# A change to a kernel

A Trainium2 kernel in Tile. Each change is traced through the code before it is run; then its result is given, and at the end why.

## The inputs

From the reference program:

~~~python
kernel_name = 'mk_hybrid_d1_jaxref_r4_7b71c8'
~~~

The reference program's inputs, by name, type and shape:

~~~text
L0_attn_a_x: float32 [8, 512, 256]
L0_attn_a_qkv_w: float32 [768, 256]
L0_attn_a_qkv_b: float32 [768]
L0_attn_a_out_w: float32 [256, 256]
L0_attn_a_out_b: float32 [256]
L0_attn_b_Wq: float32 [256, 256]
L0_attn_b_Wk: float32 [256, 256]
L0_attn_b_Wv: float32 [256, 256]
L0_attn_b_Wo: float32 [256, 256]
L0_ffn_Wq: float32 [256, 256]
L0_ffn_routers: float32 [255, 256]
L0_ffn_leaf_keys: float32 [256, 256]
L0_ffn_leaf_values: float32 [256, 256]
L0_ffn_Wout_w: float32 [256, 256]
L0_ffn_Wout_b: float32 [256]
~~~

## The kernel

This version passes the check below.

~~~python
from collections import deque
from contextlib import ExitStack
import numpy as np
import concourse.bass as bass
import concourse.tile as tile
from concourse import mybir
from concourse._compat import with_exitstack
from concourse.masks import make_causal_mask, make_identity
F32 = mybir.dt.float32
F32R = mybir.dt.float32r
AF = mybir.ActivationFunctionType
ALU = mybir.AluOpType
AX = mybir.AxisListType
PSUM = bass.MemoryType.PSUM
P = 128
B, S, D = 8, 512, 256
H, HD = 16, 16
NG, NJ = 4, 4
NT = S // P
NC = D // P
LEAVES = 256
NODES = LEAVES - 1
DEPTH = 8
EPS = 1e-5
MASKED = -1.0e30
LOWEST = -3.0e38
SCALE = 1.0 / HD**0.5
STEPS = NG * NT * 2
LEAD = 12
class Consts:
    pass
class Units:
    def __init__(self):
        self.now = 0
        self.queues = [[], [], []]
    def add(self, gen, kind="v", delay=0, rank=2):
        entry = [kind, self.now + delay, gen]
        self.queues[rank].append(entry)
        return entry
    def _advance(self, entry):
        said = next(entry[2], None)
        if said is None:
            entry[2] = None
            for queue in self.queues:
                queue[:] = [e for e in queue if e is not entry]
        else:
            entry[0], entry[1] = said[0], self.now + said[1]
    def pull(self, *kinds):
        for kind in kinds:
            for queue in self.queues:
                for entry in queue:
                    if entry[0] == kind and entry[1] <= self.now:
                        self._advance(entry)
                        return
    def finish(self, entry):
        while entry[2] is not None:
            self._advance(entry)
    def tick(self):
        self.now += 1
@with_exitstack
def hybrid_kernel(ctx, tc, x, a_qk, a_v, a_o, a_qk_b, a_v_b, a_o_b, b_q, b_k, b_v, b_o,
                  f_q, f_routers, f_values, f_out, f_out_b, cos, sin, leaf_scale, out):
    nc = tc.nc
    const = ctx.enter_context(tc.tile_pool(name="const", bufs=1))
    stream = ctx.enter_context(tc.tile_pool(name="stream", bufs=1))
    def load(ap, name, pool=const, tag=None):
        t = pool.tile([P, ap.shape[0] // P, ap.shape[1]], F32, tag=tag or name, name=name)
        nc.sync.dma_start(t, ap.rearrange("(c p) n -> p c n", p=P))
        return t
    def load_row(ap, name):
        t = const.tile([P, ap.shape[1]], F32, tag=name, name=name)
        nc.sync.dma_start(t, ap.to_broadcast([P, ap.shape[1]]))
        return t
    def load_as_is(ap, name):
        t = const.tile(list(ap.shape), F32, tag=name, name=name)
        nc.sync.dma_start(t, ap)
        return t
    xs = []
    def load_x(b):
        t = stream.tile([P, NT, D], F32, tag=f"x{b}", name=f"x{b}")
        nc.sync.dma_start(t, x[b].rearrange("(t p) d -> p t d", p=P))
        xs.append(t)
    ident = const.tile([P, P], F32, tag="ident", name="ident")
    make_identity(nc, ident)
    neg_half = const.tile([P, NT], F32, tag="neg_half", name="neg_half")
    nc.gpsimd.memset(neg_half, -0.5)
    ones = const.tile([P, P], F32R, tag="ones", name="ones")
    nc.vector.memset(ones.bitcast(F32), 1.0)
    ms = [const.tile([P, S], F32R, tag=f"m{i}", name=f"m{i}") for i in range(2)]
    for m in ms:
        nc.gpsimd.memset(m.bitcast(F32), 0.0)
    load_x(0)
    wa, wb = Consts(), Consts()
    qk = load(a_qk, "a_qk", tag="w_qk")
    wa.q, wa.k = qk[:, :, :D], qk[:, :, D:]
    wa.qk_b = load_as_is(a_qk_b, "a_qk_b")
    wa.v = load(a_v, "a_v", tag="w_v")
    load_x(1)
    wa.o = load(a_o, "a_o", tag="w_o")
    v_b = load_as_is(a_v_b, "a_v_b")
    out_b = load_row(a_o_b, "a_o_b")
    mask = const.tile([P, S], F32, tag="mask", name="mask")
    nc.gpsimd.memset(mask, 0.0)
    make_causal_mask(nc, mask[:, S - P :], MASKED)
    pool1 = ctx.enter_context(tc.tile_pool(name="w1", bufs=1))
    pool2 = ctx.enter_context(tc.tile_pool(name="w2", bufs=2))
    pool5 = ctx.enter_context(tc.tile_pool(name="w5", bufs=5))
    raws = [
        load(w, n, pool1, tag)
        for w, n, tag in ((f_q, "f_q", "lpT"), (f_routers, "f_routers", "th"),
                          (f_values, "f_values", "lp"), (f_out, "f_out", "out"))
    ]
    banks = ctx.enter_context(tc.tile_pool(name="banks", bufs=7, space=PSUM))
    dram = ctx.enter_context(tc.tile_pool(name="apart", bufs=2, space=bass.MemoryType.DRAM))
    ps_av = ctx.enter_context(tc.tile_pool(name="ps_av", bufs=1, space=PSUM))
    def bank(shape, name):
        return banks.tile(shape, F32, tag="ps", name=name)
    load_x(2)
    f_bias = load_row(f_out_b, "f_out_b")
    leaf_scale = load_as_is(leaf_scale, "leaf_scale")
    for b in range(3, B):
        load_x(b)
    cos = load(cos, "cos")[:, 0, :]
    sin = load(sin, "sin")[:, 0, :]
    vs, ks, qs, outs, avs, lesses = [], {}, {}, {}, {}, {}
    for i in range(2):
        v = pool1.tile([P, NT, H, HD, 2], F32, tag=f"v{i}", name=f"v{i}")
        nc.vector.memset(v, 1.0)
        vs.append(v)
    units = Units()
    wg = const.tile([P, NC, NODES], F32, tag="wg", name="wg")
    wl = const.tile([P, NC, D], F32, tag="wl", name="wl")
    def chains():
        for to, left, right in ((wg, raws[0], raws[1]), (wl, raws[2], raws[3])):
            n = to.shape[2]
            for m in range(NC):
                ps = bank([P, D], f"w{n}_{m}")
                for k in range(NC):
                    nc.tensor.matmul(
                        ps[:, :n], lhsT=left[:, k, m * P : (m + 1) * P], rhs=right[:, k, :],
                        start=k == 0, stop=k == NC - 1,
                    )
                if to is wl:
                    nc.vector.tensor_scalar(to[:, m, :], ps[:, :n], leaf_scale[:, m : m + 1], None, ALU.mult)
                else:
                    nc.scalar.copy(to[:, m, :], ps[:, :n])
                yield "big", 1
    def fold_bias():
        vb = pool1.tile([P, NC, P], F32, tag="vb", name="vb")
        for c in range(NC):
            nc.vector.tensor_copy(vb[:, c, :], v_b[:, c : c + 1].to_broadcast([P, P]))
        ps = bank([P, D], "vbo")
        for c in range(NC):
            nc.tensor.matmul(ps, lhsT=vb[:, c, :], rhs=wa.o[:, c, :], start=c == 0, stop=c == NC - 1)
        nc.vector.tensor_tensor(out_b, ps, out_b, ALU.add)
    def layer_norm(b, name, got):
        x = xs[b]
        stats = pool2.tile([P, NT, 6], F32, tag="ln_stats", name=f"ln_stats{name}")
        mv = pool2.tile([P, NT, 2], F32, tag="ln_mv", name=f"ln_mv{name}")
        for t in range(NT):
            nc.vector.bn_stats(stats[:, t, :], x[:, t, :])
            nc.vector.bn_aggr(mv[:, t, :], stats[:, t, :])
            if t == 1:
                yield "v", 0
        yield "g", 1
        less_mean = pool2.tile([P, NT], F32, tag="ln_less", name=f"ln_less{name}")
        nc.gpsimd.tensor_scalar(less_mean, mv[:, :, 0], -1.0, None, ALU.mult)
        rstd = pool2.tile([P, NT], F32, tag="ln_rstd", name=f"ln_rstd{name}")
        nc.gpsimd.tensor_scalar(rstd, mv[:, :, 1], EPS, None, ALU.add)
        nc.gpsimd.tensor_tensor(rstd, rstd, neg_half, ALU.pow)
        xn = pool2.tile([P, NT, D], F32, tag="xn", name=f"xn{name}")
        for t in range(NT):
            if t % 2 == 0:
                yield "g", 0
            nc.gpsimd.tensor_scalar(
                xn[:, t, :], x[:, t, :], less_mean[:, t : t + 1], rstd[:, t : t + 1], ALU.add, ALU.mult
            )
        got.append(xn)
    def add_bias(b, bias):
        for t in range(0, NT, 2):
            yield "g", 0
            part = xs[b][:, t : t + 2, :]
            nc.gpsimd.tensor_tensor(part, part, bias.unsqueeze(1).to_broadcast([P, 2, D]), ALU.add)
    def transposed(dst, src, c, name):
        ps = bank([P, NT, P], name)
        for t in range(NT):
            nc.tensor.transpose(ps[:, t, :], src[:, t, c * P : (c + 1) * P], ident)
        nc.scalar.copy(dst[:, c, :], ps.rearrange("p t q -> p (t q)"))
    def by_tokens(srcT, w, n, tt, name):
        ps = bank([P, 2, D], name)
        for i in range(2):
            t = 2 * tt + i
            for c in range(NC):
                nc.tensor.matmul(
                    ps[:, i, :n], lhsT=srcT[:, c, t * P : (t + 1) * P], rhs=w[:, c, :],
                    start=c == 0, stop=c == NC - 1,
                )
        return ps
    def halves(raw, hl, which, n, c):
        on = nc.vector if n >= B else nc.gpsimd
        on.tensor_tensor(hl[:, 1, :], raw, hl[:, 0, :].bitcast(F32), ALU.subtract)
        if n >= B:
            at, step, groups = 2 * c, 4, slice(0, NG)
        else:
            at, step, groups = 0, 2, slice(2 * c, 2 * c + 2)
        for half in range(2):
            src = hl.bitcast(F32)[:, half, :]
            if which:
                nc.sync.dma_start(ks[n].bitcast(F32)[at + half :: step, groups, :], src)
            else:
                nc.sync.dma_start(qs[n][0].bitcast(F32)[at + half :: step, groups, :], src)
                nc.sync.dma_start(qs[n][1].bitcast(F32)[at + 1 - half :: step, groups, :], src)
    def pre(n):
        causal, b = divmod(n, B)
        if n == B:
            wqk = const.tile([P, NC, 2 * D], F32, tag="w_qk", name="b_qk")
            for i, a in enumerate((b_q, b_k)):
                nc.sync.dma_start(wqk[:, :, D * i : D * (i + 1)], a.rearrange("(c p) n -> p c n", p=P))
            wb.q, wb.k = wqk[:, :, :D], wqk[:, :, D:]
            wb.v = load(b_v, "b_v", tag="w_v")
        w = wb if causal else wa
        got = []
        yield from layer_norm(b, f"n{n}", got)
        xn = got[0]
        xnT = pool2.tile([P, NC, S], F32, tag="xnT", name=f"xnT{n}")
        qs[n] = [pool2.tile([P, NG, S], F32R, tag=f"q{i}", name=f"q{i}_{n}") for i in range(2)]
        ks[n] = pool2.tile([P, NG, S], F32R, tag="k", name=f"k{n}")
        for c in range(NC):
            yield "small", 0 if c else 1
            transposed(xnT, xn, c, f"xt{n}_{c}")
        def values(tt):
            ps = by_tokens(xnT, w.v, D, tt, f"v{n}{tt}")
            for i in range(2):
                to = vs[n % 2][:, 2 * tt + i, :, :, 0]
                nc.scalar.copy(to, ps[:, i, :].rearrange("p (h d) -> p h d", h=H))
        for which in range(2):
            wt = (w.q, w.k)[which]
            raws, hls = [], []
            for c in range(NC):
                yield "big", 0 if c or which else 1
                ps = bank([P, S], f"qk{n}{which}{c}")
                for k in range(NC):
                    nc.tensor.matmul(
                        ps, lhsT=wt[:, k, c * P : (c + 1) * P], rhs=xnT[:, k, :],
                        start=k == 0, stop=k == NC - 1,
                    )
                hls.append(pool2.tile([P, 2, S], F32R, tag="hl", name=f"hl{n}{which}{c}"))
                if causal:
                    for i, table in enumerate((cos, sin) if c == 0 else (sin, cos)):
                        raws.append(pool1.tile([P, S], F32, tag=f"r{c}{i}", name=f"r{n}{which}{c}{i}"))
                        nc.vector.tensor_tensor(raws[-1], ps, table, ALU.mult)
                else:
                    raws.append(pool1.tile([P, S], F32, tag=f"r{which}{c}", name=f"r{n}{which}{c}"))
                    at = 2 * which + c
                    for to in (raws[c], hls[c][:, 0, :]):
                        nc.scalar.activation(to, ps, AF.Identity, bias=w.qk_b[:, at : at + 1])
            for c in range(NC):
                yield "g", 0 if c else 1
                if causal:
                    nc.gpsimd.tensor_tensor(raws[c], raws[c], raws[2 + c], (ALU.subtract, ALU.add)[c])
                else:
                    halves(raws[c], hls[c], which, n, c)
                if which == 0:
                    yield "big", 0
                    values(c)
            if causal:
                yield "g", 1
                for c in range(NC):
                    nc.scalar.copy(hls[c][:, 0, :], raws[c])
                for c in range(NC):
                    yield "v", 0 if c else 1
                    halves(raws[c], hls[c], which, n, c)
        if n == 0:
            fold_bias()
        if not causal:
            yield from add_bias(b, out_b)
    def passes(todo):
        for i in range(len(todo[0][1])):
            for ps, operands in todo:
                lhsT, rhs = operands[i]
                nc.tensor.matmul(ps, lhsT=lhsT, rhs=rhs, start=i == 0, stop=i == len(operands) - 1)
    def maxima(n, g, u):
        causal = n >= B
        qt = (u + LEAD // 2) % NT
        if u == 0:
            lesses[n, g] = pool2.tile([P, NJ, NT], F32, tag="most", name=f"most{n}_{g}")
        most = lesses[n, g]
        width = (qt + 1) * P if causal else S
        got, todo = [], []
        for j in range(NJ):
            ps = bank([P, S], f"mx{n}_{g}_{qt}_{j}")
            rows = slice(32 * j, 32 * j + 32)
            rhs = ks[n][rows, g, :width]
            todo.append((ps[:, :width], [(q[rows, g, qt * P : (qt + 1) * P], rhs) for q in qs[n]]))
            got.append((j, ps))
        passes(todo)
        for j, ps in got:
            at = most[:, j, qt : qt + 1]
            if causal:
                seen = pool1.tile([P, S], F32, tag="seen", name=f"seen{n}_{g}_{qt}_{j}")
                nc.vector.tensor_tensor_reduce(
                    out=seen[:, :width], in0=ps[:, :width], in1=mask[:, S - width :], scale=1.0,
                    scalar=LOWEST, op0=ALU.add, op1=ALU.max, accum_out=at,
                )
            else:
                nc.vector.tensor_reduce(at, ps, AX.X, ALU.max)
        if u == NT - 1:
            most = lesses.pop((n, g))
            less = pool2.tile([P, NJ, 2, NT], F32R, tag="less", name=f"less{n}_{g}")
            nc.vector.tensor_scalar(less[:, :, 0, :], most, -1.0, None, ALU.mult)
            nc.vector.scalar_tensor_tensor(
                less[:, :, 1, :], most, -1.0, less[:, :, 0, :].bitcast(F32), ALU.mult, ALU.subtract
            )
            units.add(put(n, g, less), "small", 2, rank=0)
    def put(n, g, less):
        ps = bank([2 * NJ * NT, P], f"lessT{n}_{g}")
        nc.tensor.transpose(ps, less.bitcast(F32).rearrange("p j h t -> p (j h t)"), ident)
        rows = pool2.tile([2 * NJ * NT, P], F32, tag="rows", name=f"rows{n}_{g}")
        nc.scalar.copy(rows, ps)
        nc.sync.dma_start(ms[g % 2].bitcast(F32)[:: HD, :], rows)
        return
        yield
    def scores(n, g, kt):
        first = kt * P if n >= B else 0
        got, todo = [], []
        for j in range(NJ):
            ps = bank([P, S], f"st{n}_{g}_{kt}_{j}")
            rows = slice(32 * j, 32 * j + 32)
            lhsT = ks[n][rows, g, kt * P : (kt + 1) * P]
            todo.append((ps[:, : S - first], [(lhsT, q[rows, g, first:]) for q in qs[n]]
                         + [(ones[rows, :], ms[g % 2][rows, first:])]))
            got.append(ps)
        passes(todo)
        pts = []
        for pair in range(2):
            pt = pool5.tile([P, 2, S], F32, tag="pt", name=f"pt{n}_{g}_{kt}_{pair}")
            for i, ps in enumerate(got[2 * pair : 2 * pair + 2]):
                nc.scalar.activation(pt[:, i, : S - first], ps[:, : S - first], AF.Exp, scale=SCALE)
            if n >= B:
                nc.gpsimd.affine_select(
                    out=pt[:, :, :P], in_=pt[:, :, :P], pattern=[[0, 2], [1, P]],
                    compare_op=ALU.is_ge, fill=0.0, base=0, channel_multiplier=-1,
                )
            pts.append(pt)
        return pts
    def weigh(n, g, kt, pts):
        if kt == 0:
            avs[n, g] = ps_av.tile([P, S], F32, tag="av", name=f"av{n}_{g}")
        av = avs[n, g]
        first = kt * P if n >= B else 0
        for j in range(NJ):
            nc.tensor.matmul(
                av[32 * j : 32 * j + 32, first:], lhsT=vs[n % 2][:, kt, g * NJ + j, :, :].rearrange("p d s -> p (d s)"),
                rhs=pts[j // 2][:, j % 2, : S - first], start=kt == 0, stop=kt == NT - 1,
            )
        if kt == NT - 1:
            o4 = pool1.tile([P, S], F32, tag="o4", name=f"o4{n}_{g}")
            nc.scalar.copy(o4, avs.pop((n, g)))
            if g == 0:
                outs[n] = (
                    pool2.tile([P, NC, S], F32, tag="out", name=f"out{n}"),
                    pool2.tile([P, NC, S // HD], F32, tag="few", name=f"few{n}"),
                )
            outT, few = outs[n]
            to, c = slice(g % 2 * 64, g % 2 * 64 + 64), g // 2
            nc.sync.dma_start(few[to, c, :], o4[1 :: 2 * HD, :])
            nc.sync.dma_start(outT[to, c, :], o4[::2, :])
            if g % 2:
                units.add(divide(n, c), "v", 3, rank=0)
    trees = {}
    def divide(n, c):
        outT, few = outs[n]
        inv = pool2.tile([P, S // HD], F32, tag="inv", name=f"inv{n}_{c}")
        nc.vector.reciprocal(inv, few[:, c, :])
        apart = dram.tile([H // NC, S], F32, tag="apart", name=f"apart{n}_{c}")
        nc.sync.dma_start(apart.rearrange("h (a r) -> (h a) r", a=HD), inv)
        den = pool1.tile([P, S], F32, tag="den", name=f"den{n}_{c}")
        nc.sync.dma_start(den, apart.unsqueeze(1).to_broadcast([H // NC, HD, S]))
        yield "g", 6
        nc.gpsimd.tensor_tensor(outT[:, c, :], outT[:, c, :], den, ALU.mult)
        if c == NC - 1:
            trees[n] = units.add(post(n), "big", 2)
    def add_to_x(b, ps, tt):
        part = xs[b][:, 2 * tt : 2 * tt + 2, :]
        nc.vector.tensor_tensor(part, ps, part, ALU.add)
    def post(n):
        causal, b = divmod(n, B)
        if n == B:
            wb.o = load(b_o, "b_o", tag="w_o")
        outT = outs.pop(n)[0]
        for tt in range(NT // 2):
            add_to_x(b, by_tokens(outT, (wb if causal else wa).o, D, tt, f"y{n}_{tt}"), tt)
            yield ("v", 1) if tt else ("big", 0)
        yield from tree(n, b)
    def tree(n, b):
        got = []
        yield from layer_norm(b, f"t{n}", got)
        xn = got[0]
        xnT = pool2.tile([P, NC, S], F32, tag="xnT", name=f"txnT{n}")
        for c in range(NC):
            yield "small", 0 if c else 1
            transposed(xnT, xn, c, f"txt{n}_{c}")
        th = pool1.tile([P, NT, LEAVES], F32, tag="th", name=f"th{n}")
        for tt in range(NT // 2):
            yield "big", 0 if tt else 1
            ps = by_tokens(xnT, wg, NODES, tt, f"z{n}_{tt}")
            nc.scalar.activation(
                th[:, 2 * tt : 2 * tt + 2, :NODES], ps[:, :, :NODES], AF.Tanh, scale=0.5
            )
        yield from add_bias(b, f_bias)
        lp = None
        for level in range(DEPTH):
            m = 1 << level
            new = pool1.tile([P, NT, 2 * m], F32, tag=f"lp{level % 2}" if level < DEPTH - 1 else "lp",
                             name=f"lp{n}_{level}")
            pairs = new.rearrange("p t (n s) -> p t n s", s=2)
            of_level = th[:, :, m - 1 : 2 * m - 1]
            for side, one in enumerate((-1.0, 1.0)):
                if level == DEPTH - 1 or (side == 0 and level in (0, 3, 5, 6)):
                    yield "v", 0
                if lp is None:
                    nc.vector.tensor_scalar(pairs[:, :, :, side], of_level, one, None, ALU.add)
                else:
                    nc.vector.scalar_tensor_tensor(
                        pairs[:, :, :, side], of_level, one, lp, ALU.add, ALU.mult
                    )
            lp = new
        lpT = pool1.tile([P, NC, S], F32, tag="lpT", name=f"lpT{n}")
        for c in range(NC):
            yield "small", 0 if c else 1
            transposed(lpT, lp, c, f"lt{n}_{c}")
        for tt in range(NT // 2):
            yield "big", 0 if tt else 1
            add_to_x(b, by_tokens(lpT, wl, D, tt, f"ty{n}_{tt}"), tt)
        if n >= B:
            nc.sync.dma_start(out[b].rearrange("(t p) d -> p t d", p=P), xs[b])
    def place(i):
        n, i = divmod(i, STEPS)
        g, i = divmod(i, 2 * NT)
        return n, g, i // 2
    total = 2 * B * STEPS
    pres = {0: units.add(pre(0), rank=1)}
    units.finish(pres.pop(0))
    pres[1] = units.add(pre(1), rank=1)
    units.add(chains(), "big", 2)
    waiting = deque()
    for i in range(-LEAD, total + 2):
        ahead = i + LEAD
        if ahead < total and ahead % STEPS == 0:
            n = ahead // STEPS
            if n in pres:
                units.finish(pres.pop(n))
            if 0 < n < 2 * B - 1:
                if n + 1 >= B:
                    units.finish(trees[n + 1 - B])
                pres[n + 1] = units.add(pre(n + 1), rank=1)
        if i % 2 == 0:
            if ahead < total:
                maxima(*place(ahead))
            units.pull("big", "small")
        else:
            if 0 <= i < total:
                waiting.append((*place(i), scores(*place(i))))
            if len(waiting) > 1 or (i >= total and waiting):
                weigh(*waiting.popleft())
            units.pull("small", "big") if i >= total else units.pull("small")
        units.pull("v")
        units.pull("g")
        units.tick()
    while any(units.queues):
        for kind in ("big", "small", "v", "g"):
            units.pull(kind)
        units.tick()
    in_program_order(tc)
def in_program_order(tc):
    last = {}
    order = mybir.DependencyInfo(mybir.DependencyClass.NoSync, mybir.DependencyReason.DATA)
    for ins in list(tc.nc.cur_bb.bb.instructions):
        if ins.engine in last:
            tc.add_manual_dep(ins, last[ins.engine].name, order, reason="in_program_order")
        last[ins.engine] = ins
def _layouts(inputs):
    get = lambda name: np.asarray(inputs["L0_" + name])
    by_head = np.arange(D).reshape(NG, NJ, HD)
    a_order = np.concatenate([by_head[2 * c : 2 * c + 2].transpose(1, 2, 0).reshape(-1) for c in (0, 1)])
    b_order = np.concatenate([by_head[:, :, s::2].transpose(1, 2, 0).reshape(-1) for s in (0, 1)])
    qkv_w, qkv_b = get("attn_a_qkv_w"), get("attn_a_qkv_b")
    arrays = {
        "x": get("attn_a_x"),
        "a_qk": np.concatenate([qkv_w[:D][a_order], qkv_w[D : 2 * D][a_order]]).T,
        "a_v": qkv_w[2 * D :].T,
        "a_o": get("attn_a_out_w").T,
        "a_qk_b": np.concatenate([qkv_b[:D][a_order], qkv_b[D : 2 * D][a_order]]).reshape(4, P).T,
        "a_v_b": qkv_b[2 * D :].reshape(NC, P).T,
        "a_o_b": get("attn_a_out_b").reshape(1, D),
        "b_q": get("attn_b_Wq")[b_order].T,
        "b_k": get("attn_b_Wk")[b_order].T,
        "b_v": get("attn_b_Wv").T,
        "b_o": get("attn_b_Wo").T,
        "f_q": get("ffn_Wq"),
        "f_routers": get("ffn_routers").T,
        "f_values": get("ffn_leaf_values").T,
        "f_out": get("ffn_Wout_w").T,
        "f_out_b": get("ffn_Wout_b").reshape(1, D),
    }
    rates = (10000.0 ** (-(2.0 * np.arange(HD // 2)) / HD)).astype(np.float32)
    angles = (np.arange(S, dtype=np.float32)[None, :] * rates[:, None]).astype(np.float64)
    rows = np.tile(np.repeat(np.arange(HD // 2), NG), NJ)
    arrays["cos"] = np.cos(angles).astype(np.float32)[rows]
    arrays["sin"] = np.sin(angles).astype(np.float32)[rows]
    lefts = DEPTH - np.array([bin(i).count("1") for i in range(LEAVES)])
    arrays["leaf_scale"] = ((-1.0) ** lefts * 0.5**DEPTH).astype(np.float32).reshape(NC, P).T
    return {name: np.ascontiguousarray(a) for name, a in arrays.items()}
def kernel(**inputs):
    import concourse.bacc as bacc
    from concourse.bass_utils import run_bass_kernel_spmd
    nc = bacc.Bacc("TRN2", target_bir_lowering=False, num_devices=1)
    arrays = _layouts(inputs)
    args = {
        name: nc.dram_tensor(name, a.shape, mybir.dt.from_np(a.dtype), kind="ExternalInput").ap()
        for name, a in arrays.items()
    }
    args["out"] = nc.dram_tensor("out", (B, S, D), F32, kind="ExternalOutput").ap()
    with tile.TileContext(nc) as tc:
        hybrid_kernel(tc, **args)
    r = run_bass_kernel_spmd(nc, [arrays], core_ids=[0])
    return r.results[0]["out"]
~~~

## The check

Each version is built for the chip and then run in the instruction-level simulator with its race detector on. The run must end, and the outputs must be finite and agree with the reference within bounds. A version can fail by a data race, a semaphore race, a deadlock, NaN or inf, wrong values, a read of memory that it has not written, or a refusal by the build. The simulator fills memory that was never written with NaN and refuses most reads of bytes that still belong to an earlier tile. Tile gives a tile its slot at its first write; tiles of one tag take their slots in the order in which the code first writes them, while other ready work may be reordered; a deadlock over slots is found when the kernel is built. The race detector takes semaphore waits and drains, with what follows from them, as order. Queue order serves between TensorE's matmuls and transposes, except in the row-tile case below; on another engine it does not order a compute instruction's write after an earlier compute instruction's read, whatever the distance. It also counts as data races, when nothing orders them, two engines on one PSUM bank and 32-partition quadrant, reads included; two matmuls from different row tiles of one tiling mode into one bank and quadrant; and two Pool instructions in which different Q7 cores both read or both write the same 16 partitions, the cores being counted from each operand's start partition. A wait on an engine's compute instruction covers its earlier compute instructions. Most reads of SBUF or PSUM bytes last written under another tensor's name are refused, padding included.

## Change 1, to the kernel above

~~~diff
--- before.py
+++ after.py
@@ -27,11 +27,14 @@
 SCALE = 1.0 / HD**0.5
 STEPS = NG * NT * 2
 LEAD = 12
+FULL, TRANSPOSE, TENSOR = 12, 4, 11
+START, VECTOR = 150, 3500
 class Consts:
     pass
 class Units:
     def __init__(self):
         self.now = 0
+        self.tensor = self.vector = 0
         self.queues = [[], [], []]
     def add(self, gen, kind="v", delay=0, rank=2):
         entry = [kind, self.now + delay, gen]
@@ -51,10 +54,23 @@
                 for entry in queue:
                     if entry[0] == kind and entry[1] <= self.now:
                         self._advance(entry)
-                        return
+                        return True
+        return False
     def finish(self, entry):
         while entry[2] is not None:
             self._advance(entry)
+    def share(self):
+        self.tensor = min(self.tensor, TENSOR // 2) + TENSOR
+        self.vector = min(self.vector, VECTOR // 2) + VECTOR
+    def spend(self, tensor=0, vector=0):
+        self.tensor -= tensor
+        self.vector -= vector
+    def products(self):
+        while self.tensor > 0 and self.pull("big", "small"):
+            pass
+    def reductions(self):
+        if self.vector > 0:
+            self.pull("v")
     def tick(self):
         self.now += 1
 @with_exitstack
@@ -144,6 +160,7 @@
                     nc.vector.tensor_scalar(to[:, m, :], ps[:, :n], leaf_scale[:, m : m + 1], None, ALU.mult)
                 else:
                     nc.scalar.copy(to[:, m, :], ps[:, :n])
+                units.spend(tensor=FULL // 2)
                 yield "big", 1
     def fold_bias():
         vb = pool1.tile([P, NC, P], F32, tag="vb", name="vb")
@@ -160,6 +177,7 @@
         for t in range(NT):
             nc.vector.bn_stats(stats[:, t, :], x[:, t, :])
             nc.vector.bn_aggr(mv[:, t, :], stats[:, t, :])
+            units.spend(vector=D + 2 * START)
             if t == 1:
                 yield "v", 0
         yield "g", 1
@@ -186,19 +204,28 @@
         for t in range(NT):
             nc.tensor.transpose(ps[:, t, :], src[:, t, c * P : (c + 1) * P], ident)
         nc.scalar.copy(dst[:, c, :], ps.rearrange("p t q -> p (t q)"))
-    def by_tokens(srcT, w, n, tt, name):
-        ps = bank([P, 2, D], name)
-        for i in range(2):
-            t = 2 * tt + i
-            for c in range(NC):
-                nc.tensor.matmul(
-                    ps[:, i, :n], lhsT=srcT[:, c, t * P : (t + 1) * P], rhs=w[:, c, :],
-                    start=c == 0, stop=c == NC - 1,
-                )
-        return ps
+        units.spend(tensor=TRANSPOSE)
+    def by_tokens(srcT, w, n, name, evict, delay=0):
+        t = 0
+        while t < NT:
+            yield "big", delay
+            delay = 0
+            count = 2 if t < NT - 1 and units.tensor > FULL // 2 else 1
+            ps = bank([P, 2, D], f"{name}_{t}")
+            for i in range(count):
+                for c in range(NC):
+                    nc.tensor.matmul(
+                        ps[:, i, :n], lhsT=srcT[:, c, (t + i) * P : (t + i + 1) * P], rhs=w[:, c, :],
+                        start=c == 0, stop=c == NC - 1,
+                    )
+            units.spend(tensor=FULL * count // 2)
+            evict(ps, t, count)
+            t += count
     def halves(raw, hl, which, n, c):
         on = nc.vector if n >= B else nc.gpsimd
         on.tensor_tensor(hl[:, 1, :], raw, hl[:, 0, :].bitcast(F32), ALU.subtract)
+        if n >= B:
+            units.spend(vector=S + START)
         if n >= B:
             at, step, groups = 2 * c, 4, slice(0, NG)
         else:
@@ -228,11 +255,12 @@
         for c in range(NC):
             yield "small", 0 if c else 1
             transposed(xnT, xn, c, f"xt{n}_{c}")
-        def values(tt):
-            ps = by_tokens(xnT, w.v, D, tt, f"v{n}{tt}")
-            for i in range(2):
-                to = vs[n % 2][:, 2 * tt + i, :, :, 0]
+        def values(ps, t, count):
+            for i in range(count):
+                to = vs[n % 2][:, t + i, :, :, 0]
                 nc.scalar.copy(to, ps[:, i, :].rearrange("p (h d) -> p h d", h=H))
+        free = (n - 1) * STEPS + 2 + LEAD
+        vals[n] = units.add(by_tokens(xnT, w.v, D, f"v{n}", values), "big", max(1, free - units.now), rank=1)
         for which in range(2):
             wt = (w.q, w.k)[which]
             raws, hls = [], []
@@ -244,8 +272,10 @@
                         ps, lhsT=wt[:, k, c * P : (c + 1) * P], rhs=xnT[:, k, :],
                         start=k == 0, stop=k == NC - 1,
                     )
+                units.spend(tensor=FULL)
                 hls.append(pool2.tile([P, 2, S], F32R, tag="hl", name=f"hl{n}{which}{c}"))
                 if causal:
+                    units.spend(vector=2 * (S + START))
                     for i, table in enumerate((cos, sin) if c == 0 else (sin, cos)):
                         raws.append(pool1.tile([P, S], F32, tag=f"r{c}{i}", name=f"r{n}{which}{c}{i}"))
                         nc.vector.tensor_tensor(raws[-1], ps, table, ALU.mult)
@@ -260,9 +290,6 @@
                     nc.gpsimd.tensor_tensor(raws[c], raws[c], raws[2 + c], (ALU.subtract, ALU.add)[c])
                 else:
                     halves(raws[c], hls[c], which, n, c)
-                if which == 0:
-                    yield "big", 0
-                    values(c)
             if causal:
                 yield "g", 1
                 for c in range(NC):
@@ -294,6 +321,7 @@
             todo.append((ps[:, :width], [(q[rows, g, qt * P : (qt + 1) * P], rhs) for q in qs[n]]))
             got.append((j, ps))
         passes(todo)
+        units.spend(vector=NJ * (width + START + (START // 2 if causal else 0)))
         for j, ps in got:
             at = most[:, j, qt : qt + 1]
             if causal:
@@ -311,7 +339,8 @@
             nc.vector.scalar_tensor_tensor(
                 less[:, :, 1, :], most, -1.0, less[:, :, 0, :].bitcast(F32), ALU.mult, ALU.subtract
             )
-            units.add(put(n, g, less), "small", 2, rank=0)
+            units.spend(vector=2 * (2 * NJ + START))
+            units.add(put(n, g, less), "row", 2, rank=0)
     def put(n, g, less):
         ps = bank([2 * NJ * NT, P], f"lessT{n}_{g}")
         nc.tensor.transpose(ps, less.bitcast(F32).rearrange("p j h t -> p (j h t)"), ident)
@@ -367,11 +396,12 @@
             nc.sync.dma_start(outT[to, c, :], o4[::2, :])
             if g % 2:
                 units.add(divide(n, c), "v", 3, rank=0)
-    trees = {}
+    trees, vals = {}, {}
     def divide(n, c):
         outT, few = outs[n]
         inv = pool2.tile([P, S // HD], F32, tag="inv", name=f"inv{n}_{c}")
         nc.vector.reciprocal(inv, few[:, c, :])
+        units.spend(vector=8 * S // HD + START)
         apart = dram.tile([H // NC, S], F32, tag="apart", name=f"apart{n}_{c}")
         nc.sync.dma_start(apart.rearrange("h (a r) -> (h a) r", a=HD), inv)
         den = pool1.tile([P, S], F32, tag="den", name=f"den{n}_{c}")
@@ -380,17 +410,19 @@
         nc.gpsimd.tensor_tensor(outT[:, c, :], outT[:, c, :], den, ALU.mult)
         if c == NC - 1:
             trees[n] = units.add(post(n), "big", 2)
-    def add_to_x(b, ps, tt):
-        part = xs[b][:, 2 * tt : 2 * tt + 2, :]
-        nc.vector.tensor_tensor(part, ps, part, ALU.add)
+    def to_x(b):
+        def add(ps, t, count):
+            part = xs[b][:, t : t + count, :]
+            nc.vector.tensor_tensor(part, ps[:, :count, :], part, ALU.add)
+            units.spend(vector=count * D + START)
+        return add
     def post(n):
         causal, b = divmod(n, B)
         if n == B:
             wb.o = load(b_o, "b_o", tag="w_o")
         outT = outs.pop(n)[0]
-        for tt in range(NT // 2):
-            add_to_x(b, by_tokens(outT, (wb if causal else wa).o, D, tt, f"y{n}_{tt}"), tt)
-            yield ("v", 1) if tt else ("big", 0)
+        yield from by_tokens(outT, (wb if causal else wa).o, D, f"y{n}", to_x(b))
+        yield "v", 1
         yield from tree(n, b)
     def tree(n, b):
         got = []
@@ -401,12 +433,11 @@
             yield "small", 0 if c else 1
             transposed(xnT, xn, c, f"txt{n}_{c}")
         th = pool1.tile([P, NT, LEAVES], F32, tag="th", name=f"th{n}")
-        for tt in range(NT // 2):
-            yield "big", 0 if tt else 1
-            ps = by_tokens(xnT, wg, NODES, tt, f"z{n}_{tt}")
+        def gates(ps, t, count):
             nc.scalar.activation(
-                th[:, 2 * tt : 2 * tt + 2, :NODES], ps[:, :, :NODES], AF.Tanh, scale=0.5
+                th[:, t : t + count, :NODES], ps[:, :count, :NODES], AF.Tanh, scale=0.5
             )
+        yield from by_tokens(xnT, wg, NODES, f"z{n}", gates, 1)
         yield from add_bias(b, f_bias)
         lp = None
         for level in range(DEPTH):
@@ -424,14 +455,13 @@
                     nc.vector.scalar_tensor_tensor(
                         pairs[:, :, :, side], of_level, one, lp, ALU.add, ALU.mult
                     )
+                units.spend(vector=NT * m + START)
             lp = new
         lpT = pool1.tile([P, NC, S], F32, tag="lpT", name=f"lpT{n}")
         for c in range(NC):
             yield "small", 0 if c else 1
             transposed(lpT, lp, c, f"lt{n}_{c}")
-        for tt in range(NT // 2):
-            yield "big", 0 if tt else 1
-            add_to_x(b, by_tokens(lpT, wl, D, tt, f"ty{n}_{tt}"), tt)
+        yield from by_tokens(lpT, wl, D, f"ty{n}", to_x(b), 1)
         if n >= B:
             nc.sync.dma_start(out[b].rearrange("(t p) d -> p t d", p=P), xs[b])
     def place(i):
@@ -441,6 +471,7 @@
     total = 2 * B * STEPS
     pres = {0: units.add(pre(0), rank=1)}
     units.finish(pres.pop(0))
+    units.finish(vals.pop(0))
     pres[1] = units.add(pre(1), rank=1)
     units.add(chains(), "big", 2)
     waiting = deque()
@@ -454,21 +485,24 @@
                 if n + 1 >= B:
                     units.finish(trees[n + 1 - B])
                 pres[n + 1] = units.add(pre(n + 1), rank=1)
+        if i % STEPS == 0 and i // STEPS in vals:
+            units.finish(vals.pop(i // STEPS))
         if i % 2 == 0:
+            units.share()
             if ahead < total:
                 maxima(*place(ahead))
-            units.pull("big", "small")
+            units.products()
         else:
             if 0 <= i < total:
                 waiting.append((*place(i), scores(*place(i))))
             if len(waiting) > 1 or (i >= total and waiting):
                 weigh(*waiting.popleft())
-            units.pull("small", "big") if i >= total else units.pull("small")
-        units.pull("v")
+            units.pull("row")
+        units.reductions()
         units.pull("g")
         units.tick()
     while any(units.queues):
-        for kind in ("big", "small", "v", "g"):
+        for kind in ("row", "big", "small", "v", "g"):
             units.pull(kind)
         units.tick()
     in_program_order(tc)
~~~

### Trace

1. The diff in order.
 - Constants and `Units`: adds `tensor`/`vector` credits, `share`, `spend`, `products`, `reductions`; `pull` returns True or False. This changes only when generators emit code.
 - `chains`, `layer_norm`, `transposed`, `halves`, `maxima`, `divide` and the tree levels: add `spend` calls, no device operation.
 - `by_tokens`: becomes a generator. It fills a `[P, 2, D]` tile of tag `ps` with one or two token tiles and calls `evict(ps, t, count)`.
 - `pre`: the value products leave the generator and become entry `vals[n]` at rank 1. This touches `xnT` (2 slots), `w_v` (1 slot) and `vs[n % 2]`.
 - `put`: its kind is now "row", pulled on odd ticks; it writes `ms[g % 2]`.
 - `post`, `tree`: use `to_x`, `gates` and the new generator; they touch `xs`, `th`, `wl`, `wg`.
 - Main loop: `vals` is finished at `i % STEPS == 0`; budgets replace single pulls.

2. Shapes in `by_tokens`. `count = 2 if t < NT - 1 and units.tensor > FULL // 2 else 1`. The possible walks are t=0,2; 0,1,2,3; 0,1,3 and 0,2,3, and t+i never exceeds 3. With count 1 only `ps[:, 0, :n]` is written. `gates` reads `ps[:, :count, :NODES]`, `add` reads `ps[:, :count, :]` with n=256, and `values` reads `ps[:, i, :]` for i < count, so no unwritten PSUM is read. The groups for i=0 and i=1 share a bank, but the first is complete when the second's `start` clears bits. The Trainium skill's PSUM page says that bits, not data, are cleared. This closes.

3. Are `vs[n % 2]` bytes overwritten in code order before the weighing of n-2 ends? `now = i + 12`. The last scores of n-2 are at i=(n-1)*32-1, and their weigh runs two steps later at i=(n-1)*32+1, so now=(n-1)*32+13. `free = (n - 1) * STEPS + 2 + LEAD` is (n-1)*32+14, and the entry is eligible no earlier. For n=2: weigh at 45, first write at 46 or later. This closes by one tick.

4. Are the values there before use? `pre(n)` is finished at now=n*32, which registers `vals[n]`; `units.finish(vals.pop(i // STEPS))` runs at now=n*32+12. The first weigh of n is at i=n*32+3, now=n*32+15. For n=0 the finish follows `pre(0)` directly. At i=512 key 16 is absent. No missing entry, no stale values.

5. `xnT` has two slots and `vals[n]` now reads it late. Could a third tile be first written ahead, in code order, of reads of the first? The next pre's transpose is "small", and `pull("big", "small")` scans all ranks for "big" first. From (n-1)*32+14 on, or from its registration, `vals[n]` is an eligible "big" with delay 0. So `pre(n+1)`, begun at n*32, cannot write its `xnT` through `products` before `vals[n]` is exhausted. The forced finish of `pre(n+1)` at (n+1)*32 comes after the forced finish of `vals[n]`. Before offset 14 only one tree's `txnT` can come between, which takes the other slot. A tree's own pending `z` is also "big" and goes before a later small. The rotation closes.

6. `qs[n]`, `ks[n]` reuse the slots of n-2, whose last scores are emitted at offset 11. Can the new pace write earlier? Layer norm ends at offset 5 at best, both transposes can go at 6, both first products at 8 (credit 16, 4, -8), and `halves` for c=0 at 9 by "g". So yes: these DMAs stand before the scores of offset 11 in code. Tile then holds the DMA until the tile's release, and the sync queue stands behind it. Does PE up to offset 11 need anything from behind it on that queue? The row for (n-1, g=0) is pulled at offset 9 before "g", hence in front. The row for (n-2, g=3) went at offset 1. The o4 copies and the last divide come at 13 and 16. The second `hl` pair could wait on the blocked DMA, but the second `halves` is at offset 10 after `products`, so its products come at 12, after the scores. No cycle.

7. `w_v` has one slot. `wb.v = load(b_v, "b_v", tag="w_v")` runs at the first advance of `pre(8)`, at tick 224 or later, and must wait for `vals[7]`, eligible from 206. If `vals[7]` were still unemitted then, the sync queue would stand behind that load. Credits: 11 per two ticks, 176 per sequence, against 8+48+24 for a pre with values and 88 for a tree, 168 in all. Rank 1 goes ahead of the trees among bigs. Rank 1 needs 80 after its layer norm, which starts near 192 and may slip a few ticks on vector credit. From 200 to 228 there are 15 shares, 165 credits, against those 80 plus whatever tree work precedes the transposes. That leaves room, though the exact tick was not simulated; it stays a residual risk.

8. The start: `pre(0)` and `vals[0]` leave tensor credit at -80, so nothing is pulled until tick 14 (-80+88=8). `wg` and `wl` come from `chains`, first in rank 2, four advances. Tree 0 cannot reach `z` before its weigh at 45 plus 3, 6, 2 and a layer norm. Ticks 14 to 56 give about 240 credits against about 160 for rank 1, so the 24 for `chains` fit. `raws` slots `th`, `lpT`, `lp` are reused only after those reads. This closes.

9. Rows: `put` is added at tick 8g+6 of its sequence, ready at 8g+8, pulled at 8g+9; scores (g, 0) come at 8g+13. The earlier reader of `ms[g % 2]`, group g-2, ends at 8g+3. Ordered, and the tail loop includes "row".

10. Vector credit: without the mask a sequence costs about 16*2648 + 1456 + 4448 + 812 + 2648 + 4440 = 56172 against 56000, so trees slip very little. With the mask it is about 56600, a slip of a few ticks over eight sequences. `th` (one slot) needs the levels of tree n emitted before `z` of tree n+1; the older tree stands earlier in the queue and has 32 ticks. `finish(trees[n + 1 - B])` still protects `xs[b]`. The two-slot `out` tile of n is read by `y` well before n+2 writes it near offset 85: its "big" entry starts near 58 and the rank 2 work ahead of it is about 48.

11. Races: no manual semaphore or raw tile is introduced, and every new reader uses a named Tile tile, so Tile's waits cover the moved reads. `in_program_order` adds only same-engine edges along code order. PSUM evictions keep their engines, and GpSimd gains no PSUM operand. No space is added.

12. Weighing: a slot deadlock is the only fault with a plausible path, through `w_v` at sequence 8 or slipped trees, and the credit counts speak against both. The riskiest new access is the late read of `xnT` and `wa.v` by `vals[n]`; for `xnT` it is closed by "big" before "small" in `self.pull("big", "small")` and by rank 1, and for `wa.v` it rests on the credit counts of step 7. The forecast is a pass.

Verdict before the run: it passes the check (chance of passing: 76 in 100).

### Result

The version deadlocked.

~~~text
DeadlockException: Deadlock detected!
Tile th5_7051 (needed by I-7170, InstActivation from kernel.py::437) is waiting for a slot of tag 'th' of pool 'w1' (bufs=1); all of that tag's slots are held by th4_6497.
Tile mx7_3_2_2_7203 (needed by I-7207, InstMatmult from kernel.py::308) is waiting for a slot of tag 'ps' of pool 'banks' (bufs=7); all of that tag's slots are held by mx7_3_2_0_7201, mx7_3_2_1_7202, st7_1_1_0_7172, st7_1_1_1_7173, st7_1_1_2_7174, st7_1_1_3_7175, z5_0_7167.
If the tiles on a line above must be live at the same time, raise bufs= for their tag or give some of them another tag.
  line 558, in kernel: with tile.TileContext(nc) as tc:
~~~

## Trying a fix

The message says that I-7170, the Tanh in `gates`, first writes th5 while th4 holds the only slot of `th`. The bank line follows: z5_0 waits for that Tanh and six tiles of mx7 and st7 hold the rest. Tree 4's level reads of th4 therefore stand behind z5_0 in code. Step 10 rested on queue order, but `pull` skips an entry whose kind does not match: while tree 4 waits for "small" or "g", tree 5 advances, and `self.vector > 0` withholds tree 4's levels while `products` emits z5. That new gate in `reductions` sets it off; unmasked work costs 13804 against 13632 left by maxima. A repair must order whole trees, since `lp`, `lpT` and the two `xnT` slots share the hazard. `w_v` needs the same order before its reload.

~~~diff
--- before.py
+++ after.py
@@ -241,4 +241,6 @@
         causal, b = divmod(n, B)
         if n == B:
+            if n - 1 in vals:
+                units.finish(vals[n - 1])
             wqk = const.tile([P, NC, 2 * D], F32, tag="w_qk", name="b_qk")
             for i, a in enumerate((b_q, b_k)):
@@ -426,4 +428,6 @@
         yield from tree(n, b)
     def tree(n, b):
+        while n and trees[n - 1][2] is not None:
+            yield "v", 1
         got = []
         yield from layer_norm(b, f"t{n}", got)
~~~

Tree n now starts its layer norm only after tree n-1 has emitted everything, so th, lp and lpT have one live tile and xnT has one tree user at most. The wait cannot loop forever: forced finishes take trees 0 to 7 in order, and the older tree is earlier in the queue. The new risk is that trees slip further, but y still runs before the wait and frees `out`. Late y products or a blocked sync queue could still show a second deadlock. Chance of passing: 72 in 100.

The patched version passed the check.

The build passes, so ordering the trees removes the cycle; the patched version was not run on a chip. The wait adds more order than `th` needs, giving up overlap of one tree's layer norm and transposes with the older tree. "A repair must order whole trees" is too strong for the reported slot: ordering at the gates, before `z{n}`, also precedes `lp` and `lpT`. It would leave a written `xnT` tile of the newer tree waiting. "13804" should be 13612, below 13632, so that sum does not show that the gate in `reductions` alone sets the fault off. The `w_v` hunk was not tested alone.

## Why change 1 failed

The rule comes from the message and the code: with one slot, the new tile's first write waits for the old tile's last read, and this is a deadlock when that read waits for work behind the write. `in_program_order` keeps each engine to code order. Here the Exps that would free the `st7` banks stand behind the Tanh, the reductions of `mx7_3_2` wait for a bank, and the last level reads of th4 stand behind those reductions on the Vector engine. Before the change, `units.pull("v")` ran every tick and, until `i` reached `total`, at most one big was pulled per two ticks. That pacing, not a rule in the code, protected the slot.

On a chip. The build stops while the instructions are being ordered, so no program exists and nothing reaches a chip.

The trace in hindsight. Step 10 went wrong at "the older tree stands earlier in the queue and has 32 ticks": `pull` selects by kind, so queue position does not order `th`. Step 12 named slipped trees as a path to a deadlock and then dismissed it on the credit counts.

The sum of step 10 is off too. The `less` term is 4 * 316 = 1264, not 1456, so an unmasked sequence costs 55980 of 56000. Each pair that `to_x` takes as two single tiles adds 150, so one split overspends. With the mask the sum is 56436. `min(self.vector, VECTOR // 2)` also discards saved credit. Slack this thin should have prompted a search for a forced order of consecutive trees; the code has only `finish(trees[n + 1 - B])`, which acts for n + 1 >= B. The exact tick at which the trees close up was not traced.

Step 7 left `w_v` as a residual risk. The message does not name it, and the patched version guards that load, so the runs do not show whether the load needed it. The list of walks in step 2 leaves out 0, 1, 2, whose last step takes a pair; `t + i` still stays at 3 or below, so its conclusion holds.

To carry over. When credit-based pacing replaces fixed pulls, check for each single-slot tag whether the new tile's first write can be emitted before the old tile's last read. Where it can, check whether that read then waits for work behind the write. Queue position does not rule this out when the pull selects by kind.
